# A change to a kernel

A Trainium2 kernel in raw Bass. Each change is traced through the code before it is run; then its result is given, and at the end why.

## The inputs

From the reference program:

~~~python
kernel_name = 'mk_seq_postln_d1_jaxref_r8_310f0e'
~~~

The reference program's inputs, by name, type and shape:

~~~text
L0_attn_x: float32 [16, 512, 128]
L0_attn_Wq: float32 [128, 128]
L0_attn_Wk: float32 [128, 128]
L0_attn_Wv: float32 [128, 128]
L0_attn_Wo: float32 [128, 128]
L0_attn_G1: float32 [128, 8]
L0_attn_G2: float32 [8, 128]
L0_attn_gamma: float32 [128]
L0_attn_beta: float32 [128]
L0_attn_theta: float32 [16, 1, 8]
L0_ffn_router_w: float32 [8, 128]
L0_ffn_rg: float32 [8, 128, 512]
L0_ffn_ru: float32 [8, 128, 512]
L0_ffn_rd: float32 [8, 512, 128]
L0_ffn_sg: float32 [128, 1024]
L0_ffn_su: float32 [128, 1024]
L0_ffn_sd: float32 [1024, 128]
~~~

## The kernel

This version passes the check below. Parts that the changes do not touch are left out, as marked.

~~~python
import concourse.bass as bass
from concourse import mybir
from contextlib import ExitStack
f32 = mybir.dt.float32
f32r = mybir.dt.float32r
bf16 = mybir.dt.bfloat16
i32 = mybir.dt.int32
u32 = mybir.dt.uint32
ALU = mybir.AluOpType
ACT = mybir.ActivationFunctionType
AX = mybir.AxisListType
P = 128
D = 128
B, S = 16, 512
NC = S // P
T = 64
NS = S // T - 1
H, HD = 16, 8
E, FR, FS = 8, 512, 1024
# ... lines 20 to 25 left out
LATE = 3
NB = 6
DIRECT = 10
EARLY = B - LATE
GROUPS = [(0, 4), (4, 4), (8, 2)]
EPS = 1e-5
# ... lines 32 to 36 left out
def build(nc, x, wqk, wvg, g1t, g2, wo, gamma, beta, theta, rwt, rg, ru, rd, sg, su, sd, out):
    x_v = x.rearrange("b (c p) d -> b p c d", p=P)
    out_v = out.rearrange("b (c p) d -> b p c d", p=P)
    ctx = ExitStack()
    with ctx:
        def sb(name, shape, dt=f32):
            return ctx.enter_context(nc.sbuf_tensor(name, shape, dt))
        def sem(name):
            return ctx.enter_context(nc.semaphore(name))
# ... lines 46 to 48 left out
        x1_d = nc.dram_tensor("x1_rows", [LATE, P, NC * D], f32, kind="Internal").ap()
        ident = sb("ident", [P, P])
        causal = sb("causal", [P, T])
        before = sb("before", [P, P], bf16)
# ... lines 53 to 58 left out
        minus_half = sb("minus_half", [P, 8])
# ... lines 60 to 68 left out
        rwt_s = sb("rwt_s", [P, E])
# ... lines 70 to 79 left out
        xhi = xgT_hi[:, 1, 0:2 * S].rearrange("p (i n) -> p i n", i=2)
        xlo = xgT_lo[:, 1, 0:2 * S].rearrange("p (i n) -> p i n", i=2)
# ... lines 82 to 84 left out
        QM = sb("QM", [P, 2, 2, 2, 4, P])
        Kt = sb("Kt", [P, 2, NC, 256])
        VP = sb("VP", [P, 2, NC, 512])
        EM = sb("EM", [P, 2, 2, 8, T])
# ... lines 89 to 100 left out
        x1T = sb("x1T", [P, S])
        st = sb("st", [P, NC, 6])
        mv = sb("mv", [P, NC, 2])
        mv2 = sb("mv2", [P, NC, 2])
        ve = sb("ve", [P, NC])
# ... lines 106 to 132 left out
        sd_s = flat_of(EM)[:, 0:FS].rearrange("p (f d) -> p f d", d=D)
# ... lines 134 to 143 left out
        hs = flat(he).rearrange("p (f n) -> p f n", n=S)
        hs_lo = [part[:, S * k:S * (k + 1)] for part in (flat(we_hi[:, 0]), flat(we_lo[:, 0]), xgT_hi[:, 0], xgT_lo[:, 0]) for k in (0, 1)]
        ac = flat(QM)[:, 0:NB * NC * P].rearrange("p (i c d) -> p i c d", i=NB, c=NC)
        x1t = sb("x1t", [P, 2, NC, D])
        expert = sb("expert", [P, 1])
        second = sb("second", [P, CT])
        share = sb("share", [P, 2, CT])
        goal_i = sb("goal_i", [P, 2, CT], i32)
        mv3 = sb("mv3", [P, NB, NC, 2])
        minus_mean = sb("minus_mean", [P, NB, NC])
        rs3 = sb("rs3", [P, NB, NC])
        shift = sb("shift", [P, NB, NC])
        EB2 = ctx.enter_context(nc.psum_tensor("energy_banks", [P, 2, 512], f32))
        banks = [ctx.enter_context(nc.psum_tensor(f"bank{i}", [P, 512], f32)) for i in range(6)]
        PB, OB, SBK, GB, UB = banks[0:2], banks[2], banks[3], banks[4], banks[5]
        EB = [EB2[:, 0], EB2[:, 1], GB, UB]
        ld_w = sem("weights_loaded"); ld_q = sem("wqk_loaded"); ld_g = sem("wv_g1_g2_loaded"); ld_t = sem("theta_loaded"); z_vp = sem("values_cleared"); z_qm = sem("q_by_head_cleared"); ld_x = sem("x_loaded"); c_pool = sem("pool_constants"); c_id = sem("identity")
        c_dve = sem("dve_constants"); c_sin = sem("table_ready"); c_g = sem("g1g2_product"); c_warm = sem("act_table_warm")
        pe_xT = sem("x_transposed")
        pe_qk = sem("qk_projected")
        pe_vg = sem("vg_projected")
        pe_kt = sem("k_by_token")
        pe_E = sem("energies")
        pe_S = sem("state_summed")
        pe_av0 = sem("first_block_out")
        pe_av = sem("attention_out")
        pe_wo = sem("wo_projected")
# ... lines 171 to 174 left out
        pe_dn = sem("shared_down")
        a_hh = sem("hidden_hi"); v_hl = sem("hidden_lo"); a_dT = sem("down_copied"); pe_dT = sem("down_turned_back")
        a_x1h = sem("x1hi_ready"); v_x1l = sem("x1lo_ready"); a_sf = sem("shared_silu"); v_h = sem("shared_hidden"); v_xs = sem("shared_added")
# ... lines 178 to 189 left out
        sp_x1 = sem("sums_stored"); xs_free = sem("sums_kept")
        e_ld = sem("expert_weights_loaded"); e_ldx = sem("expert_rows_loaded"); e_xT = sem("e_transposed"); e_gt = sem("e_gate"); e_gu = sem("e_up"); e_dn = sem("e_down")
        e_hi = sem("e_xhi"); e_lo = sem("e_xlo"); e_silu = sem("e_silu"); e_h = sem("e_hidden"); e_y = sem("e_copied")
        e_w = sem("e_weights_split"); s_ld = sem("shared_loaded"); sd_ld = sem("shared_down_loaded_again"); s_w = sem("shared_split")
        e_ix = sem("e_goal_steps"); e_goal = sem("e_goals")
        e_sc = (sem("e_scattered_even"), sem("e_scattered_odd"))
        m_ld = [sem(f"m_loaded{i}") for i in range(NB)]; m_st = [sem(f"m_stored{i}") for i in range(NB)]
        m_x1 = (sem("x1_loaded_even"), sem("x1_loaded_odd")); m_x1T = sem("m_x1_transposed"); m_a = sem("m_x1T_ready")
# ... lines 198 to 203 stand in the diff
        def last(n):
            return min(n, B - 1)
        def within(b, lo, hi):
            return lo <= b <= hi
        def stage1(eng, step, blocks=range(-1, B)):
            for b in blocks:
                step(b, b % 2)
        def shared_turn(b):
# ... lines 212 to 220 left out
        def position_bank(b):
            if no_ffn(b):
                return GB[:, 0:8 * NC]
            return SBK[:, P:P + 8 * NC]
        def stage2(eng, step):
            for e in range(E):
                step(e, e % 2)
        def stage3(eng, group):
            for g in range(LATE + 1):
                group(g)
        def late(i):
            return (B - 4, B - 3, B - 1)[i]
# ... lines 233 to 235 left out
        EARLY_SUMS = [m for m in range(B) if m not in [late(i) for i in range(LATE)]]
        JOBS = [[(m, False) for m in EARLY_SUMS[0:3]]]
        for g in range(1, LATE):
            JOBS.append([(late(g - 1), True)] + [(m, False) for m in EARLY_SUMS[5 * g - 2:5 * g + 3]])
        JOBS.append([(late(LATE - 1), True)])
        FIRST_JOB = [sum(len(x) for x in JOBS[:g]) for g in range(LATE + 1)]
# ... lines 242 to 244 left out
        def _(sp):
# ... lines 246 to 266 left out
            xg_r = xg_d.rearrange("(e p j) d -> e p j d", e=E, p=P)
            def step(b, par):
                if within(b, 0, 13):
# ... lines 270 to 273 left out
                if no_ffn(b) or b == B + 1:
# ... lines 275 to 279 left out
                    else:
                        n = [late(i) for i in range(LATE)].index(b - 2)
# ... lines 282 to 290 left out
                if within(b, -1, 14):
# ... lines 292 to 294 left out
                    for g2 in (0, 1):
                        need(sp, pe_E, 8 * b + 4 * g2 + 4)
                        for h in range(8):
                            rows = slice(16 * h, 16 * h + 16)
                            sp.dma_start(QM[rows, g2, :, :, h % 4].rearrange("p t c n -> p (t c) n"),
                                         QT[rows, 1 - par, g2].rearrange("p t (c n) -> p (t c) n", c=2)).then_inc(g_qm[g2], 16)
                if b == B:
                    sp.wait_ge(pe_av, 4 * B)
                    keep_sum(SPARE, DIRECT)
                    sp.dma_start(sd_s, sd.rearrange("(f p) d -> p f d", p=P)).then_inc(sd_ld, 16)
# ... lines 305 to 313 left out
            def step(e, par):
                if within(e, 0, E - 2):
# ... lines 316 to 319 left out
                if within(e, 0, E - 3):
# ... lines 321 to 325 left out
            def load_x1(n):
                need(sp, m_x1T, n - 2)
                sp.dma_start(x1t[:, 1 - n % 2].rearrange("p c d -> p (c d)"), x1_d[n - 1]).then_inc(m_x1[1 - n % 2], 16)
            def load_sums(n):
                if n < B:
                    need(sp, m_st[n % NB], 16 * (n // NB))
                    sp.dma_start(ac[:, n % NB].rearrange("p c d -> p (c d)"), sum_b[ALL_JOBS[n][0]]).then_inc(m_ld[n % NB], 16)
            sp.wait_ge(e_goal, E)
            sp.wait_ge(e_xT, 3 * E)
# ... lines 335 to 347 stand in the diff
                    sp.dma_start(out_v[m], ac[:, n % NB]).then_inc(m_st[n % NB], 16)
# ... lines 349 to 355 stand in the diff
            g.memset(ident[:], 0.0).then_inc(c_id, 1)
            gp.wait_ge(c_id, 1)
            g.affine_select(out=ident[:], in_=ident[:], compare_op=ALU.not_equal, fill=1.0, base=0,
                            pattern=[[-1, P]], channel_multiplier=1).then_inc(c_id, 1)
            g.memset(zeros[:], 0.0).then_inc(c_pool, 1)
            g.iota(pos_n, [[1, FINE]], base=0, channel_multiplier=0,
                   allow_small_or_imprecise_dtypes=True).then_inc(c_pool, 1)
            g.memset(bits[:], 1.0).then_inc(c_pool, 1)
            gp.wait_ge(c_pool, 3)
            g.affine_select(out=bits[:], in_=bits[:], compare_op=ALU.is_ge, fill=0.0, base=0,
                            pattern=[[-16, 8]], channel_multiplier=1).then_inc(c_pool, 1)
            gp.wait_ge(c_pool, 4)
# ... lines 368 to 373 left out
            g.memset(minus_half[:], -0.5).then_inc(c_pool, 1)
# ... lines 375 to 379 left out
            for n, rows in ((13, slice(0, T)), (14, slice(T, P))):
                gp.wait_ge(c_pool, n)
                g.affine_select(out=causal[rows], in_=causal[rows], compare_op=ALU.is_ge, fill=0.0, base=0,
                                pattern=[[1, T]], channel_multiplier=-1).then_inc(c_pool, 1)
            gp.wait_ge(c_pool, 15)
# ... lines 385 to 389 left out
            gp.wait_ge(c_pool, 17)
# ... lines 391 to 397 left out
            gp.wait_ge(c_dve, 25)
            g.memset(VP[:, 1], 0.0).then_inc(c_pool, 1)
            g.memset(empty[:], 0.0).then_inc(c_pool, 1)
            gp.wait_ge(c_pool, 23)
            g.memset(empty[:].rearrange("p (j w) -> p j w", w=RW)[:, :, D:D + 1], NOWHERE).then_inc(c_pool, 1)
            xg_r = xg_d.rearrange("(e p j) d -> e p (j d)", e=E, p=P)
            gp.wait_ge(ld_w, 4 * 16)
            def step(b, par):
                f = b + 1
                def first_rstd(n):
                    need(gp, v_ve, 2 * n - 1)
                    g.tensor_tensor(rs[:], ve[:], minus_half[:, 0:NC], ALU.pow).then_inc(g_r1, 1)
                if within(b, 1, B - 1):
                    first_rstd(b)
                if within(b, 1, B):
                    need(gp, v_ve, 2 * b)
                    g.tensor_tensor(rr[:, 1 - par], vq[:], minus_half[:].rearrange("p (a c) -> p a c", a=2),
                                    ALU.pow).then_inc(g_r2, 1)
                if within(b, -1, 14):
                    need(gp, ld_x, 16 * (f + 1))
                    need(gp, v_ln, 8 * (f - 1))
                    g.tensor_tensor(xb[:, 1 - par], xin[:, 1 - par], bet[:].unsqueeze(1).broadcast_to([P, NC, D]),
                                    ALU.add).then_inc(g_xb, 1)
                if b == 0:
                    gp.wait_ge(s_ld, 48)
                    for i in range(3):
                        hi, lo = (ws_hi[:, i], ws_lo[:, i]) if i < 2 else (flat(sd_hi), flat(sd_lo))
                        g.tensor_copy(hi, sraw[i]).then_inc(s_w, 1)
                        gp.wait_ge(s_w, 2 * i + 1)
                        g.tensor_tensor(lo, sraw[i], hi.bitcast(f32), ALU.subtract).then_inc(s_w, 1)
                if b in (0, 1):
                    gp.wait_ge(c_pool, 24)
                    gp.wait_ge(g_qm[1], P * (b + 1))
                    for e in range(b * E // 2, (b + 1) * E // 2):
                        gp.dma_start(xg_r[e], empty[:]).then_inc(g_sc, 16)
                if within(b, 2, B + 1):
                    need(gp, g_sc, P * (b - 1))
                    need(gp, v_slot, b - 1)
                    need(gp, v_e0, b - 1)
                    need(gp, v_tok, b - 1)
                    need(gp, a_tw, b - 1)
# ... lines 439 to 444 left out
            stage1(gp, step, range(-1, B + 2))
            gp.wait_ge(pe_vg, 2 * B)
            gp.wait_ge(pe_dn, SPARE + 1)
            def split(k, kp):
                for i in (0, 1):
                    need(gp, e_ld, 48 * (k + 1))
                    g.tensor_copy(we_hi[:, kp, i], wraw[:, kp, i]).then_inc(e_w, 1)
                    need(gp, e_w, 4 * k + 2 * i + 1)
                    g.tensor_tensor(we_lo[:, kp, i], wraw[:, kp, i], we_hi[:, kp, i].bitcast(f32),
                                    ALU.subtract).then_inc(e_w, 1)
            split(0, 0)
            gp.wait_ge(sp_x1, 16 * EARLY)
            gp.wait_ge(sp_x1b, rows_stored(B + 1))
            def step(e, par):
                if within(e, 0, E - 2):
                    split(e + 1, 1 - par)
                need(gp, e_goal, e + 1)
                need(gp, e_sc[1 - par], 8 * CT * (e + par))
                for n, (t0, cnt) in enumerate(GROUPS):
                    need(gp, e_y, 3 * e + n + 1)
                    for t in range(t0, t0 + cnt):
                        g.indirect_dma_start(out=sum_d, out_offset=bass.IndirectOffsetOnAxis(ap=goal_i[:, par, t:t + 1], axis=0),
                                             in_=ye[:, par, t, :], in_offset=None, bounds_check=NT - 1,
# ... lines 468 to 473 stand in the diff
                    need(gp, m_o, 4 * (n - NB + 1))
                    nc.gpsimd.tensor_tensor(rs3[:, i], ve[:], minus_half[:, 0:NC], ALU.pow).then_inc(m_r, 1)
                    need(gp, m_r, n + 1)
                    nc.gpsimd.tensor_tensor(shift[:, i], minus_mean[:, i], rs3[:, i], ALU.mult).then_inc(m_s, 1)
            stage3(gp, group)
        @block.scalar
        def _(act):
            a = nc.scalar
# ... lines 482 to 486 left out
            def silu(f, par, i):
# ... lines 488 to 491 left out
                a.activation(sq[:, i % 2], PB[i % 2][:], ACT.Silu).then_inc(a_silu, 1)
            def copy_out(b, c, par):
                need(act, pe_av, 4 * b + c + 1)
                need(act, pe_wo, b - 1)
                a.activation(oT[:, par, P * c:P * (c + 1)], OB[:, P * c:P * (c + 1)], ACT.Copy).then_inc(a_out, 1)
            def values(f, par, i):
                need(act, pe_vg, 2 * f + i + 1)
                need(act, pe_av, 4 * (f - 1))
                for c in (0, 1):
                    src = PB[i][:, 256 * c:256 * c + D].rearrange("p (j i d) -> p j i d", j=4, i=4)
                    a.activation(vp_view(par, 2 * i + c), src, ACT.Copy).then_inc(a_v, 1)
                need(act, v_y, f - 1)
                src = PB[i][:].rearrange("p (c n) -> p c n", c=2)[:, :, D:2 * D]
# ... lines 505 to 513 left out
            def hidden_hi(b, f, q=None):
                q = shared_turn(b) if q is None else q
                if q is not None:
                    n = 8 * q + f
                    need(act, v_h, n + 1)
                    if f == 0:
                        need(act, pe_dn, q)
                    a.activation(hs_hi[:, f], sf[:, n % SF], ACT.Copy).then_inc(a_hh, 1)
            def copy_down(q):
                need(act, pe_dn, q + 1)
                need(act, pe_dT, q)
                a.activation(down_T(q), UB[:], ACT.Copy).then_inc(a_dT, 1)
            def step(b, par):
                f, fp = b + 1, 1 - par
                front, core = within(b, -1, 14), within(b, 0, B - 1)
                if front:
                    need(act, pe_xT, f + 1)
                    need(act, pe_vg, 2 * f)
                    a.activation(xhi[:, 0], PB[0][:], ACT.Copy).then_inc(a_xhi, 1)
                if within(b, 2, B - 1):
                    need(act, pe_x1T, b - 1)
                    a.activation(x1T[:], PB[1][:], ACT.Copy).then_inc(a_x1T, 1)
                if 2 <= b <= DIRECT + 2:
                    need(act, a_x1T, b - 1)
                    a.activation(xhi[:, 1], x1T[:], ACT.Copy).then_inc(a_x1h, 1)
                if within(b, 1, B - 1):
# ... lines 540 to 577 left out
                if front:
                    for i in (0, 1):
                        need(act, pe_kt, 2 * f + i + 1)
                        need(act, pe_S, NS * (f - 1))
                        a.activation(Kt[:, fp, 2 * i:2 * i + 2], PB[i][:].rearrange("p (c n) -> p c n", c=2),
# ... lines 583 to 590 left out
                if within(b, 2, B - 1):
# ... lines 592 to 614 left out
            a.activation(x1T[:], PB[1][:], ACT.Copy).then_inc(a_x1T, 1)
            act.wait_ge(pe_again, 1)
            act.wait_ge(pe_up, 8 * RELOADED)
            a.activation(xhi[:, 1], OB[:], ACT.Copy).then_inc(a_x1h, 1)
# ... lines 619 to 623 left out
            a.activation(x1T[:], PB[1][:], ACT.Copy).then_inc(a_x1T, 1)
# ... lines 625 to 629 left out
            a.activation(xhi[:, 1], OB[:], ACT.Copy).then_inc(a_x1h, 1)
            for f in range(8):
                spread_silu(AGAIN, f)
            def split_late(r, n):
                need(act, m_x1T, n)
                a.activation(x1T[:], PB[1][:], ACT.Copy).then_inc(m_a, 1)
                need(act, m_a, n)
                need(act, pe_up, 8 * r)
                a.activation(xhi[:, 1], x1T[:], ACT.Copy).then_inc(a_x1h, 1)
            def step(e, par):
                def split(k, kp, groups):
                    for i in groups:
                        t0, n = GROUPS[i]
                        need(act, e_xT, 3 * k + i + 1)
                        if i == 0:
                            need(act, e_gu, 12 * (k - 1))
                        a.activation(xgT_hi[:, kp, P * t0:P * (t0 + n)], PB[(3 * kp + i) % 2][:, 0:P * n],
                                     ACT.Copy).then_inc(e_hi, 1)
# ... lines 648 to 654 left out
                last_one = e == E - 1
                if e == 0:
                    split(0, 0, (0, 1, 2))
                group(0)
                if within(e, 0, E - 2):
                    split(e + 1, 1 - par, (0, 1))
                group(1)
                if within(e, 0, E - 2):
                    split(e + 1, 1 - par, (2,))
                group(2)
                if last_one:
                    need(act, e_gu, 12 * E)
                    split_late(EARLY, 1)
            stage2(act, step)
            def group(g):
                r = EARLY + g
                def normed(n, cs=range(NC)):
                    i = n % NB
                    need(act, m_s, n + 1)
                    for c in cs:
                        a.activation(ac[:, i, c], ac[:, i, c], ACT.Identity, scale=rs3[:, i, c:c + 1],
                                     bias=shift[:, i, c:c + 1]).then_inc(m_o, 1)
                def shared_silu(f):
                    need(act, pe_gt, 8 * r + f + 1)
                    need(act, v_h, 8 * r + f - 1)
# ... lines 680 to 686 stand in the diff
                    if g > 0 and f in (0, 1):
                        normed(n - 1, (2 * f, 2 * f + 1))
                    if g > 0 and f in (3, 4):
                        normed(n, (2 * f - 6, 2 * f - 5))
                    if g > 0 and f in (5, 6):
                        normed(n + 1, (2 * f - 10, 2 * f - 9))
                if within(g, 0, LATE - 2):
                    split_late(r + 1, g + 2)
                for k in (range(n, n + 2) if g == 0 else range(n + 2, n + (5 if g < LATE - 1 else 6))):
                    normed(k)
            stage3(act, group)
        @block.vector
        def _(dve):
# ... lines 700 to 703 left out
            def link(ins):
                n_c[0] += 1
                ins.then_inc(c_dve, 1)
                dve.wait_ge(c_dve, n_c[0])
            dve.wait_ge(c_pool, 5)
            link(v.tensor_reduce(cosine[:], bits[:], AX.X, ALU.add))
            link(v.tensor_scalar(phase[:], cosine[:], 0.25, None, ALU.mult))
            for i in (0, 1):
                link(v.memset(shift_by[:, i], 0.25 * i))
            link(v.tensor_scalar(shift_by[:, :, 0:2 * COARSE], shift_by[:, :, 0:2 * COARSE], phase[:, 0:1], None, ALU.add))
            dve.wait_ge(ld_t, 16)
            for i in (0, 1):
                link(v.tensor_scalar(angle[:, COARSE * i:COARSE * (i + 1)], pos_n[:, 0:COARSE], theta_s[:, i:i + 1], float(FINE),
                                     ALU.mult, ALU.mult))
                link(v.tensor_scalar(angle[:, 2 * COARSE + FINE * i:2 * COARSE + FINE * (i + 1)], pos_n, theta_s[:, i:i + 1], None,
                                     ALU.mult))
            angles = angle[:].unsqueeze(1).broadcast_to([P, 2, PARTS])
            link(v.scalar_tensor_tensor(turns[:], angles, 0.15915494309189535, shift_by[:], ALU.mult, ALU.add))
            link(v.tensor_scalar(turns[:], turns[:], MAGIC, None, ALU.add))
            link(v.tensor_scalar(turns[:], turns[:], MAGIC, None, ALU.subtract))
            dve.wait_ge(ld_q, 16)
            link(v.tensor_copy(wqk_hi, sq[:, 0]))
            link(v.tensor_tensor(wqk_lo, sq[:, 0], wqk_hi.bitcast(f32), ALU.subtract))
            dve.wait_ge(a_xhi, 1)
            v.tensor_tensor(xlo[:, 0], PB[0][:], xhi[:, 0].bitcast(f32), ALU.subtract).then_inc(v_xlo, 1)
            for k, part in enumerate(TWO_PI):
                link(v.scalar_tensor_tensor(sines[:], turns[:], -part, angles if k == 0 else sines[:], ALU.mult, ALU.add))
            link(v.scalar_tensor_tensor(sines[:], shift_by[:], 6.283185307179586, sines[:], ALU.mult, ALU.add))
# ... lines 732 to 734 left out
            link(v.tensor_copy(sq[:, 1, D:2 * D], PB[1][:, 0:D]))
            link(v.tensor_copy(wvg_hi, sq[:, 1, 0:2 * D]))
            link(v.tensor_tensor(wvg_lo, sq[:, 1, 0:2 * D], wvg_hi.bitcast(f32), ALU.subtract))
# ... lines 738 to 743 left out
            link(v.tensor_tensor(by_place, coarse[0], fine[1], ALU.mult))
            link(v.tensor_tensor(products, coarse[1], fine[0], ALU.mult))
            link(v.tensor_tensor(table[:], table[:], KT[:, 0], ALU.add))
            dve.wait_ge(c_pool, 21)
            link(v.tensor_copy(before[:], before_f))
            def turn(f, fp, i):
# ... lines 750 to 757 left out
                v.tensor_tensor(dst, activated, angles, ALU.mult).then_inc(v_qk, 1)
            def mask(b, par, c, i):
                if within(b, 0, B - 1):
                    need(dve, pe_E, 8 * b + 2 * c + i + 1)
                    need(dve, pe_av, 4 * b + c - 1)
                    v.tensor_tensor(EM[:, c % 2, i], EB2[:, i].rearrange("p (h n) -> p h n", h=8),
                                    causal[:].unsqueeze(1).broadcast_to([P, 8, T]), ALU.mult).then_inc(v_mask, 1)
                    k = 2 * c + i
                    if k < NS:
                        need(dve, pe_S, NS * b + k + 1)
                        need(dve, pe_av, 4 * (b - 1) + (k + 1) // 2 + 1)
                        v.tensor_tensor(SM[:, k], SBK[:, 0:128], headmask[:].rearrange("p t n -> p (t n)"),
                                        ALU.mult).then_inc(v_S, 1)
            def shared_add(q, rows, bank=UB):
                if q <= SPARE:
                    need(dve, pe_dT, q + 1)
                else:
                    need(dve, pe_dn, q + 1)
                need(dve, xs_free, q + 1)
                v.tensor_tensor(xs[:, q % 2], rows, bank[:].rearrange("p (c d) -> p c d", c=NC), ALU.add).then_inc(v_xs, 1)
            def shared_hidden(b, f, q=None):
                q = shared_turn(b) if q is None else q
                if q is not None:
# ... lines 781 to 783 left out
                    v.tensor_tensor(sf[:, n % SF], sf[:, n % SF], UB[:], ALU.mult).then_inc(v_h, 1)
            def hidden_lo(b, f, q=None):
                q = shared_turn(b) if q is None else q
                if q is not None:
                    n = 8 * q + f
                    need(dve, a_hh, n + 1)
                    v.tensor_tensor(hs_lo[f], sf[:, n % SF], hs_hi[:, f].bitcast(f32), ALU.subtract).then_inc(v_hl, 1)
            def moments(src, dst, n, s_bn, s_ag):
                for c in range(NC):
                    v.bn_stats(st[:, c], src[:, c]).then_inc(s_bn, 1)
                need(dve, s_bn, 4 * n + 4)
                for c in range(NC):
                    v.bn_aggr(dst[:, c], st[:, c]).then_inc(s_ag, 1)
                need(dve, s_ag, 4 * n + 4)
            def scale_x1(b, buf):
# ... lines 799 to 801 left out
                for c in range(NC):
                    v.tensor_scalar(x1[:, buf, c, 0:D], s1[:, c], mv2[:, c, 0:1], rr[:, buf, 0, c:c + 1],
                                    ALU.subtract, ALU.mult).then_inc(v_x1, 1)
                v.tensor_scalar(x1[:, buf, :, D], x1[:, buf, :, D], 2.0 * S, None, ALU.add).then_inc(v_tok, 1)
            def gate_norm(b):
                need(dve, pe_wo, b)
                need(dve, a_th, 2 * b)
                v.scalar_tensor_tensor(y2[:].rearrange("p c d -> p (c d)"), th[:, (b - 1) % 2], 1.0, PB[0][:], ALU.add,
                                       ALU.mult).then_inc(v_y, 1)
                need(dve, v_y, b)
                moments(y2, mv, 2 * (b - 1), v_bn, v_ag)
                v.tensor_scalar(ve[:], mv[:, :, 1], 4 * EPS, None, ALU.add).then_inc(v_ve, 1)
            def centre(b):
                for c in range(NC):
                    v.scalar_tensor_tensor(wv[:, c], y2[:, c], mv[:, c, 0:1], gam[:], ALU.subtract,
                                           ALU.mult).then_inc(v_ln, 1)
            def add_input(b):
# ... lines 819 to 821 left out
                for c in range(NC):
                    v.scalar_tensor_tensor(s1[:, c], wv[:, c], rs[:, c:c + 1], xb[:, (b - 1) % 2, c], ALU.mult,
                                           ALU.add).then_inc(v_ln, 1)
            def second_moments(b):
                need(dve, v_ln, 8 * b)
                moments(s1, mv2, 2 * (b - 1) + 1, v_bn, v_ag)
                v.tensor_scalar(vq[:, 0], mv2[:, :, 1], EPS, None, ALU.add).then_inc(v_M2, 1)
            def mean_square(b):
# ... lines 830 to 832 left out
                v.tensor_tensor(vq[:, 1], vq[:, 1], mv2[:, :, 1], ALU.mult).then_inc(v_M2, 1)
                need(dve, v_M2, 3 * (b - 1) + 3)
                v.tensor_scalar(vq[:, 1], vq[:, 1], EPS_RMS, None, ALU.add).then_inc(v_ve, 1)
            def copy_logits(b):
                need(dve, pe_lg, b - 1)
                v.tensor_copy(lg[:].rearrange("p c e -> p (c e)"), PB[1][:, 0:8 * NC]).then_inc(v_lg, 1)
# ... lines 839 to 846 left out
            def choices(b, par):
                R = 9 * (b - 2)
                v.tensor_tensor(gap[:], m8[:, :, 0], m8[:, :, 1], ALU.subtract).then_inc(v_rt, 1)
                need(dve, v_rt, R + 9)
                v.tensor_tensor(gapr[:], gap[:], rr[:, par, 1], ALU.mult).then_inc(v_gap, 1)
# ... lines 852 to 856 left out
                v.tensor_tensor(mb[:], oh[:, 0:NC], oh[:, NC:2 * NC], ALU.add).then_inc(v_M, 1)
            def read_positions(b):
                need(dve, pe_pos, b - 1)
                posb = position_bank(b).rearrange("p (c e) -> p c e", c=NC)
                v.tensor_scalar(over[:], posb, float(CAP), FAR, ALU.is_ge, ALU.mult).then_inc(v_P, 1)
                v.tensor_tensor(slotv[:], posb, eoff[:], ALU.add).then_inc(v_pos, 1)
            def slots(b, par):
                v.tensor_reduce(seen_f[:], mb[:].rearrange("p c e -> p e c"), AX.X, ALU.add).then_inc(v_P, 1)
                need(dve, v_P, 4 * (b - 2) + 2)
                need(dve, v_pos, b + 1)
                v.tensor_tensor(slotv[:], slotv[:], over[:], ALU.add).then_inc(v_P, 1)
                v.tensor_tensor(seen[:], seen[:], seen_f[:], ALU.add).then_inc(v_M, 1)
                need(dve, v_P, 4 * (b - 2) + 3)
                v.tensor_copy(x1[:, par, :, D + 1], ixf[:, 0]).then_inc(v_e0, 1)
                for k in (0, 1):
                    v.tensor_tensor(pick[:, NC * k:NC * (k + 1)], oh[:, NC * k:NC * (k + 1)], slotv[:],
                                    ALU.mult).then_inc(v_M, 1)
                need(dve, v_M, 6 * (b - 2) + 6)
                v.tensor_reduce(slotf[:], pick[:], AX.X, ALU.add).then_inc(v_P, 1)
                need(dve, v_P, 4 * (b - 2) + 4)
                v.tensor_scalar(slot[:, par], slotf[:], float(SLOTS), None, ALU.min).then_inc(v_slot, 1)
            def step(b, par):
# ... lines 879 to 888 left out
                if within(b, 0, 14):
                    need(dve, a_xhi, f + 1)
                    need(dve, pe_vg, 2 * f)
                    v.tensor_tensor(xlo[:, 0], PB[0][:], xhi[:, 0].bitcast(f32), ALU.subtract).then_inc(v_xlo, 1)
# ... lines 893 to 899 left out
                if 2 <= b <= DIRECT + 2:
                    need(dve, a_x1h, b - 1)
                    v.tensor_tensor(xlo[:, 1], x1T[:], xhi[:, 1].bitcast(f32), ALU.subtract).then_inc(v_x1l, 1)
# ... lines 903 to 957 left out
            def spread_hidden(r, f):
# ... lines 959 to 961 left out
                if f == 0:
                    need(dve, pe_dn, r)
                v.tensor_tensor(hs[:, f], sf[:, f % 2], (UB[:], EB2[:, 1])[f % 2], ALU.mult).then_inc(v_h, 1)
            def rows_lo(r):
                need(dve, a_x1h, r + 1)
                v.tensor_tensor(xlo[:, 1], OB[:], xhi[:, 1].bitcast(f32), ALU.subtract).then_inc(v_x1l, 1)
# ... lines 968 to 982 left out
            shared_add(SPARE, x1t[:, 0], PB[0])
# ... lines 984 to 1001 left out
            def step(e, par):
                def goals(k, kp):
                    need(dve, e_ldx, 16 * (k + 1))
                    v.tensor_scalar(second[:], xg[:, kp, :, D + 1], expert[:, 0:1], 2.0, ALU.is_equal,
                                    ALU.mult).then_inc(e_ix, 1)
                    need(dve, e_ix, 4 * k + 1)
                    v.scalar_tensor_tensor(second[:], second[:], 1.0, xg[:, kp, :, D + 2], ALU.subtract,
                                           ALU.mult).then_inc(e_ix, 1)
                    v.tensor_scalar(expert[:], expert[:], 1.0, None, ALU.add).then_inc(e_ix, 1)
                    need(dve, e_ix, 4 * k + 3)
                    v.tensor_scalar(share[:, kp], second[:], 0.5, 0.5, ALU.mult, ALU.add).then_inc(e_ix, 1)
# ... lines 1013 to 1015 left out
                def split(k, kp, groups):
                    for i in groups:
                        t0, n = GROUPS[i]
                        need(dve, e_hi, 3 * k + i + 1)
                        if i == 0:
                            need(dve, e_gu, 12 * (k - 1))
                        cols = slice(P * t0, P * (t0 + n))
                        v.tensor_tensor(xgT_lo[:, kp, cols], PB[(3 * kp + i) % 2][:, 0:P * n],
                                        xgT_hi[:, kp, cols].bitcast(f32), ALU.subtract).then_inc(e_lo, 1)
                def group(n):
                    hp = (n + par) % 2
                    for f in range(4):
                        k = 12 * e + 4 * n + f
                        w = P * GROUPS[n][1]
                        need(dve, e_silu, k + 1)
                        need(dve, e_gu, k + 1)
                        if f == 0:
# ... lines 1033 to 1038 stand in the diff
                    if n == 0:
                        need(dve, e_sc[par], 8 * CT * (e - par))
                    v.tensor_tensor(ye[:, par, t0:t0 + cnt], (OB, SBK)[(n + par) % 2][:, 0:P * cnt].rearrange("p (t d) -> p t d", t=cnt),
                                    share[:, par, t0:t0 + cnt].unsqueeze(2).broadcast_to([P, cnt, D]), ALU.mult).then_inc(e_y, 1)
                goals(e, par)
                if e == 0:
                    split(0, 0, (0, 1, 2))
                    shared_add(AGAIN, x1[:, 0, :, 0:D])
                group(0)
                if within(e, 0, E - 2):
                    split(e + 1, 1 - par, (0, 1))
                group(1)
                if within(e, 0, E - 2):
                    split(e + 1, 1 - par, (2,))
# ... lines 1053 to 1058 stand in the diff
                r = EARLY + g
                def stats(n):
                    need(dve, m_ld[n % NB], 16 * (n // NB + 1))
                    need(dve, m_ag, 4 * n)
                    for c in range(NC):
                        v.bn_stats(st[:, c], ac[:, n % NB, c]).then_inc(m_bn, 1)
                def spread(n):
                    i = n % NB
                    need(dve, m_bn, 4 * n + 4)
                    need(dve, m_s, n - NB + 1)
                    for c in range(NC):
                        v.bn_aggr(mv3[:, i, c], st[:, c]).then_inc(m_ag, 1)
                    need(dve, m_ag, 4 * n + 4)
                    need(dve, m_r, n)
                    v.tensor_scalar(minus_mean[:, i], mv3[:, i, :, 0], -1.0, None, ALU.mult).then_inc(m_ve, 1)
                    v.tensor_scalar(ve[:], mv3[:, i, :, 1], EPS, None, ALU.add).then_inc(m_ve, 1)
                def hidden(f):
                    n = 8 * r + f
                    need(dve, a_sf, n + 1)
                    need(dve, pe_up, n + 1)
                    if f == 0:
                        need(dve, pe_dn, r)
                    v.tensor_tensor(hs[:, f], sf[:, f % 2], (UB[:], EB2[:, 1])[f % 2], ALU.mult).then_inc(v_h, 1)
                def split(n, r):
                    need(dve, a_x1h, r + 1)
                    v.tensor_tensor(xlo[:, 1], x1T[:], xhi[:, 1].bitcast(f32), ALU.subtract).then_inc(v_x1l, 1)
                def added(r, n):
                    need(dve, pe_dn, r + 1)
# ... lines 1087 to 1096 stand in the diff
                        hidden(f)
                    if g > 0 and f == 0:
                        stats(n)
                    if g > 0 and f == 1:
                        spread(n)
                    if within(g, 1, LATE - 1) and f in (2, 5):
                        stats(n + 1 + f // 5)
                    if within(g, 1, LATE - 1) and f in (3, 6):
                        spread(n + 1 + f // 6)
                if within(g, 0, LATE - 2):
                    split(g + 1, r + 1)
# ... lines 1108 to 1112 left out
        def _(pe):
# ... lines 1114 to 1119 left out
            def project(f, i):
# ... lines 1121 to 1135 left out
                three(PB[bank][:], wqk_hi[:, cols], wqk_lo[:, cols], xhi[:, 0], xlo[:, 0]).then_inc(pe_qk, 1)
            def down_by_column(q, parts):
                for f in parts:
# ... lines 1139 to 1141 left out
                    t.matmul(UB[:], sd_hi[:, f], hs_hi[:, f], start=(f == 0), stop=False)
                    t.matmul(UB[:], sd_hi[:, f], hs_lo[f], start=False, stop=False)
                    ins = t.matmul(UB[:], sd_lo[:, f], hs_hi[:, f], start=False, stop=(f == 7))
                    if f == 7:
                        ins.then_inc(pe_dn, 1)
            def down_back(q, bank):
                need(pe, a_dT, q + 1)
                for c in range(NC):
                    ins = t.transpose(bank[:, P * c:P * (c + 1)], down_T(q)[:, P * c:P * (c + 1)], ident[:])
                ins.then_inc(pe_dT, 1)
            def attend(b, par, c, s):
# ... lines 1153 to 1162 left out
                for half in (0, 1):
                    if k > 0:
                        t.matmul(OB[T * half:T * half + T, tok], SM[:, k - 1, T * half:T * half + T],
                                 QT[:, par, c // 2, half, P * (c % 2) + T * s:P * (c % 2) + T * (s + 1)], start=True, stop=False)
                for i in range(4):
                    for j in range(4):
                        h = 4 * j + i
                        ins = t.matmul(OB[32 * j:32 * j + 32, tok], VP[keys, par, c, 32 * h:32 * h + 32],
                                       EM[keys, c % 2, h % 8 // 4, h // 8 * 4 + h % 4], start=(k == 0 and i == 0), stop=(i == 3))
                ins.then_inc((pe_av0, pe_av)[s], 1)
            def step(b, par):
                f, fp = b + 1, 1 - par
                front, core = within(b, -1, 14), within(b, 0, B - 1)
                back, route = within(b, 1, B), within(b, 2, B + 1)
                def energies(c):
# ... lines 1178 to 1182 left out
                    for t2 in (0, 1):
                        for s in (0, 1):
                            tok = slice(T * s, T * (s + 1))
                            for r in (0, 1):
                                rows = slice(64 * r, 64 * r + 64)
                                ins = t.matmul(EB2[T * s:T * (s + 1), r, 256 * t2:256 * t2 + 256],
                                               KT[rows, par, t2, P * c + T * s:P * c + T * (s + 1)],
                                               QM[rows, c // 2, t2, c % 2, :, tok], start=True, stop=True)
                                if t2 == 1 and s == 1:
                                    ins.then_inc(pe_E, 1)
                def state(c, i):
# ... lines 1194 to 1203 left out
                    for half in (0, 1):
                        for j in (0, 1):
                            ins = t.matmul(SBK[64 * j:64 * j + 64, T * half:T * half + T],
# ... lines 1207 to 1209 left out
                    ins.then_inc(pe_S, 1)
                def shared_pair(f, q=None):
# ... lines 1212 to 1223 left out
                    three(GB[:], ws_hi[:, 0, ff], ws_lo[:, 0, ff], xhi[:, 1], xlo[:, 1]).then_inc(pe_gt, 1)
# ... lines 1225 to 1227 left out
                    three(UB[:], ws_hi[:, 1, ff], ws_lo[:, 1, ff], xhi[:, 1], xlo[:, 1]).then_inc(pe_up, 1)
# ... lines 1229 to 1242 left out
                if front:
                    need(pe, ld_x, 16 * (f + 1))
                    need(pe, a_kt, 2 * f)
                    for c in range(NC):
                        ins = t.transpose(PB[0][:, P * c:P * (c + 1)], xin[:, fp, c], ident[:])
                    ins.then_inc(pe_xT, 1)
                if b == -1:
                    pe.wait_ge(ld_g, 3 * 16)
                    t.matmul(PB[1][:, 0:D], g1t_s, g2_s, start=True, stop=True).then_inc(c_g, 1)
# ... lines 1252 to 1280 left out
                if front:
                    for i in (0, 1):
# ... lines 1283 to 1285 left out
                        for c in (0, 1):
                            tok = slice(P * (2 * i + c), P * (2 * i + c + 1))
                            ins = three_r(PB[i][:, 256 * c:256 * c + 256], tok)
                        ins.then_inc(pe_vg, 1)
                part(3, 0)
                shared_pair(5)
                if front:
                    need(pe, v_qk, 4 * f + 4)
                    for i in (0, 1):
                        need(pe, a_v, 4 * f + 2 * i + 2)
                        need(pe, a_th, 2 * f + i + 1)
                        for c in (0, 1):
                            for half in (0, 1):
                                ins = t.transpose(PB[i][:, 256 * c + P * half:256 * c + P * half + P],
                                                  KT[:, fp, half, P * (2 * i + c):P * (2 * i + c + 1)], ident[:])
                        ins.then_inc(pe_kt, 1)
# ... lines 1302 to 1309 left out
            def turn_x1(b, par):
# ... lines 1311 to 1313 left out
                for c in range(NC):
                    ins = t.transpose(PB[1][:, P * c:P * (c + 1)], x1[:, par, c, 0:D], ident[:])
                ins.then_inc(pe_x1T, 1)
            def project_out(b):
# ... lines 1318 to 1322 left out
                for c in range(NC):
                    ins = t.matmul(PB[0][:, P * c:P * (c + 1)], oT[:, (b - 1) % 2, P * c:P * (c + 1)], wo_s[:],
                                   start=True, stop=True)
                ins.then_inc(pe_wo, 1)
            def logits(b):
                need(pe, a_x1T, b - 1)
                need(pe, a_silu, 4 * last(b + 1) + 2)
                for c in range(NC):
                    ins = t.matmul(PB[1][:, 8 * c:8 * c + 8], x1T[:, P * c:P * (c + 1)], rwt_s[:], start=True, stop=True)
                ins.then_inc(pe_lg, 1)
# ... lines 1333 to 1353 left out
            def spread_pair(r, f):
# ... lines 1355 to 1362 left out
                three((GB[:], EB2[:, 0])[f % 2], ws_hi[:, 0, ff], ws_lo[:, 0, ff], xhi[:, 1], xlo[:, 1]).then_inc(pe_gt, 1)
# ... lines 1364 to 1369 left out
                three((UB[:], EB2[:, 1])[f % 2], ws_hi[:, 1, ff], ws_lo[:, 1, ff], xhi[:, 1], xlo[:, 1]).then_inc(pe_up, 1)
            def spread_down(r, cs):
                need(pe, v_h, 8 * r + 7)
                need(pe, sd_ld, 16)
                for c in cs:
                    for f in range(8):
                        if c == 0 and f == 7:
                            need(pe, v_h, 8 * (r + 1))
                        ins = t.matmul(UB[:, P * c:P * (c + 1)], hs[:, f, P * c:P * (c + 1)], sd_s[:, f],
                                       start=(f == 0), stop=(f == 7))
                if NC - 1 in cs:
                    ins.then_inc(pe_dn, 1)
            def turn_again(k, rows):
                need(pe, a_x1h, RELOADED + k)
                need(pe, v_x1l, RELOADED + k)
                for c in range(NC):
                    ins = t.transpose(OB[:, P * c:P * (c + 1)], rows[:, c, 0:D], ident[:])
                ins.then_inc(pe_again, 1)
# ... lines 1388 to 1398 left out
            down_back(SPARE, PB[0])
# ... lines 1400 to 1412 left out
            def turn_late(n):
                need(pe, m_x1[1 - n % 2], 16 * ((n + 1) // 2 + 1))
                for c in range(NC):
                    ins = t.transpose(PB[1][:, P * c:P * (c + 1)], x1t[:, 1 - n % 2, c], ident[:])
                ins.then_inc(m_x1T, 1)
            def step(e, par):
                def turn_rows(k, kp, groups):
                    need(pe, e_ldx, 16 * (k + 1))
                    for i in groups:
# ... lines 1422 to 1424 left out
                        for c in range(n):
                            ins = t.transpose(PB[bank][:, P * c:P * (c + 1)], xg[:, kp, t0 + c, 0:D], ident[:])
                        ins.then_inc(e_xT, 1)
                def gate_up(n):
# ... lines 1429 to 1433 left out
                    for f in range(4):
                        need(pe, e_h, 12 * e + 4 * n + f - 1)
                        ff = slice(P * f, P * (f + 1))
                        for gu in (0, 1):
                            if e == 0 and n == 0 and f == 1 and gu == 1:
                                pe.wait_ge(v_xs, EARLY)
                            three(EB[2 * gu + f % 2][:, 0:w], we_hi[:, par, gu, ff], we_lo[:, par, gu, ff],
                                  xgT_hi[:, par, cols], xgT_lo[:, par, cols]).then_inc((e_gt, e_gu)[gu], 1)
                def down(n):
# ... lines 1443 to 1445 left out
                    for c in range(GROUPS[n][1]):
                        for f in range(4):
                            ins = t.matmul((OB, SBK)[hp][:, P * c:P * (c + 1)], he[:, hp, f, P * c:P * (c + 1)],
                                           wd[:, par, f], start=(f == 0), stop=(f == 3))
                    ins.then_inc(e_dn, 1)
# ... lines 1451 to 1456 left out
                if within(e, 0, E - 2):
                    turn_rows(e + 1, 1 - par, (0, 1))
                gate_up(1)
                if within(e, 0, E - 2):
# ... lines 1461 to 1463 left out
                if e == E - 1:
# ... lines 1465 to 1468 left out
            pe.wait_ge(e_h, 12 * E)
            def group(g):
                r = EARLY + g
                if g == LATE:
                    return
                need(pe, a_x1h, r + 1)
                need(pe, v_x1l, r + 1)
                for f in range(8):
# ... lines 1477 to 1479 left out
                    three((GB[:], EB2[:, 0])[f % 2], ws_hi[:, 0, ff], ws_lo[:, 0, ff], xhi[:, 1], xlo[:, 1]).then_inc(pe_gt, 1)
                    need(pe, v_h, n - 1)
                    if f == 0:
                        need(pe, v_xs, r)
                    three((UB[:], EB2[:, 1])[f % 2], ws_hi[:, 1, ff], ws_lo[:, 1, ff], xhi[:, 1], xlo[:, 1]).then_inc(pe_up, 1)
                if within(g, 0, LATE - 2):
                    turn_late(g + 2)
                need(pe, v_h, 8 * r + 7)
                for c in range(NC):
                    for f in range(8):
                        if c == 0 and f == 7:
# ... lines 1491 to 1497 stand in the diff
    import concourse.bacc as _bacc
    from concourse import mybir as _mybir
    from concourse.bass_utils import run_bass_kernel_spmd as _run
    d = {k.split("_", 2)[2]: _np.ascontiguousarray(_np.asarray(v)) for k, v in inputs.items() if k != "L0_attn_x"}
    x = _np.ascontiguousarray(_np.asarray(inputs["L0_attn_x"]))
    def doubled(w):
        w = w.reshape(D, 2, H // 2, 1, HD)
        return _np.broadcast_to(w, (D, 2, H // 2, 2, HD)).reshape(D, 2 * P)
# ... lines 1506 to 1518 left out
~~~

## The check

Each version is built for the chip and then run in the instruction-level simulator with its race detector on. The run must end, and the outputs must be finite and agree with the reference within bounds. A version can fail by a data race, a semaphore race, a deadlock, NaN or inf, wrong values, a read of memory that it has not written, or a refusal by the build. The simulator fills memory that was never written with NaN and refuses most reads of bytes that still belong to an earlier tile.

## Change 1, to the kernel above

~~~diff
--- before.py
+++ after.py
@@ -198,6 +198,7 @@
         pe_again = sem("rows_turned_again")
         m_s = sem("m_shift"); sp_x1b = sem("x1_stored")
         m_bn = sem("m_stats"); m_ag = sem("m_moments"); m_ve = sem("m_variance_eps"); m_r = sem("m_rstd"); m_o = sem("m_normed")
+        pe_dl = sem("last_down_by_chunk"); m_la = sem("last_added"); m_ol = sem("last_normed")
         def need(eng, s, value):
             if value > 0:
                 eng.wait_ge(s, value)
@@ -335,13 +336,18 @@
             sp.wait_ge(v_xs, EARLY)
             load_x1(1)
             load_x1(2)
+            load_x1(3)
             sp.wait_ge(e_sc[0], 16 * CT * E // 2)
             sp.wait_ge(e_sc[1], 16 * CT * E // 2)
             for n in range(NB):
                 load_sums(n)
             def group(g):
-                if within(g, 1, LATE - 2):
-                    load_x1(g + 2)
+                if g == LATE:
+                    n = FIRST_JOB[g]
+                    for c in range(NC):
+                        sp.wait_ge(m_ol, c + 1)
+                        sp.dma_start(out_v[late(LATE - 1)][:, c], ac[:, n % NB, c]).then_inc(m_st[n % NB], 16)
+                    return
                 for k, (m, is_late) in enumerate(JOBS[g]):
                     n = FIRST_JOB[g] + k
                     need(sp, m_o, 4 * (n + 1))
@@ -349,7 +355,7 @@
                     load_sums(n + NB)
             stage3(sp, group)
             for i in range(NB):
-                sp.wait_ge(m_st[i], 16 * len(range(i, B, NB)))
+                sp.wait_ge(m_st[i], 16 * len(range(i, B, NB)) + 16 * (NC - 1) * (i == (B - 1) % NB))
         @block.gpsimd
         def _(gp):
             g = nc.gpsimd
@@ -468,6 +474,13 @@
                                              oob_is_err=False, compute_op=ALU.add).then_inc(e_sc[par], 16)
             stage2(gp, step)
             def group(g):
+                if g == LATE:
+                    n = FIRST_JOB[g]
+                    need(gp, m_o, 4 * (n - NB + 1))
+                    for c in range(NC):
+                        need(gp, m_ve, 2 * n + c + 1)
+                        nc.gpsimd.tensor_tensor(rs3[:, n % NB, c:c + 1], ve[:, c:c + 1], minus_half[:, 0:1], ALU.pow).then_inc(m_r, 1)
+                    return
                 for n in range(FIRST_JOB[g], FIRST_JOB[g] + len(JOBS[g])):
                     i = n % NB
                     need(gp, m_ve, 2 * (n + 1))
@@ -680,7 +693,6 @@
                     a.activation(sf[:, f % 2], (GB[:], EB2[:, 0])[f % 2], ACT.Silu).then_inc(a_sf, 1)
                 n = FIRST_JOB[g]
                 if g == LATE:
-                    normed(n)
                     return
                 for f in range(8):
                     shared_silu(f)
@@ -1033,6 +1045,9 @@
                             need(dve, e_dn, 3 * e + n - 1)
                         v.tensor_tensor(he[:, hp, f, 0:w], sq[:, f % 2, 0:w], EB[2 + f % 2][:, 0:w],
                                         ALU.mult).then_inc(e_h, 1)
+                def late_rows_lo():
+                    need(dve, a_x1h, EARLY + 1)
+                    v.tensor_tensor(xlo[:, 1], x1T[:], xhi[:, 1].bitcast(f32), ALU.subtract).then_inc(v_x1l, 1)
                 def rows(n):
                     t0, cnt = GROUPS[n]
                     need(dve, e_dn, 3 * e + n + 1)
@@ -1053,6 +1068,8 @@
                 rows(0)
                 group(2)
                 rows(1)
+                if e == E - 1:
+                    late_rows_lo()
                 rows(2)
             stage2(dve, step)
             def group(g):
@@ -1087,10 +1104,28 @@
                     need(dve, m_ld[n % NB], 16 * (n // NB + 1))
                     v.tensor_tensor(ac[:, n % NB], ac[:, n % NB], UB[:].rearrange("p (c d) -> p c d", c=NC), ALU.add).then_inc(v_xs, 1)
                     need(dve, v_xs, r + 1)
+                def last_rows(n):
+                    i = n % NB
+                    need(dve, m_ld[i], 16 * (n // NB + 1))
+                    need(dve, m_ag, 4 * n)
+                    need(dve, m_s, n)
+                    for c in range(NC):
+                        need(dve, pe_dl, c + 1)
+                        v.tensor_tensor(ac[:, i, c], ac[:, i, c], UB[:, P * c:P * (c + 1)], ALU.add).then_inc(m_la, 1)
+                        need(dve, m_la, c + 1)
+                        v.bn_stats(st[:, c], ac[:, i, c]).then_inc(m_bn, 1)
+                        need(dve, m_bn, 4 * n + c + 1)
+                        v.bn_aggr(mv3[:, i, c], st[:, c]).then_inc(m_ag, 1)
+                        need(dve, m_ag, 4 * n + c + 1)
+                        v.tensor_scalar(ve[:, c:c + 1], mv3[:, i, c, 1:2], EPS, None, ALU.add).then_inc(m_ve, 1)
+                        need(dve, m_r, n + c + 1)
+                        v.tensor_scalar(ac[:, i, c], ac[:, i, c], mv3[:, i, c, 0:1], rs3[:, i, c:c + 1],
+                                        ALU.subtract, ALU.mult).then_inc(m_ol, 1)
                 n = FIRST_JOB[g]
-                if g == 0:
-                    split(0, r)
-                else:
+                if g == LATE:
+                    last_rows(n)
+                    return
+                if g > 0:
                     added(r - 1, n)
                 for f in range(8):
                     if g < LATE:
@@ -1491,7 +1526,10 @@
                             need(pe, v_h, 8 * (r + 1))
                         ins = t.matmul(UB[:, P * c:P * (c + 1)], hs[:, f, P * c:P * (c + 1)], sd_s[:, f],
                                        start=(f == 0), stop=(f == 7))
-                ins.then_inc(pe_dn, 1)
+                    if g == LATE - 1:
+                        ins.then_inc(pe_dl, 1)
+                if g < LATE - 1:
+                    ins.then_inc(pe_dn, 1)
             stage3(pe, group)
 def kernel(**inputs):
     import numpy as _np
~~~

### Trace

1. The hunks, in order.
- Semaphores `pe_dl`, `m_la` and `m_ol` are new.
- SP issues `load_x1(3)` before the `e_sc` waits. Its last group stores four chunks as `m_ol` rises.
- The final `m_st` wait gains 48 on one slot.
- GpSimd's last group does four one-column `pow` operations on `ve` and `rs3` and writes no `shift`.
- ACT's last `normed(n)` is gone.
- DVE gets `late_rows_lo` before `rows(2)` at e = 7 and loses `split(0, r)` at g = 0.
- DVE's last group becomes `last_rows`, chunk by chunk out of `UB`.
- PE at g = 2 increments `pe_dl` after each column chunk of `UB` and no longer raises `pe_dn`.

2. Numbers. The late batches are 12, 13 and 15, so `EARLY_SUMS` has 13 entries and `JOBS` has sizes 3, 6, 6, 1. `FIRST_JOB` is [0, 3, 9, 15], so the last job is n = 15 in slot 15 % 6 = 3. Slot 3 serves n = 3, 9 and 15. Its stores add 16 + 16 + 4·16 = 96, and the final wait is 48 + 48 = 96. These agree.

3. Does `load_x1(3)` overwrite rows still in use? It writes `x1t[:, 0]`, which `load_x1(1)` filled, and waits `m_x1T` ≥ 1. That count comes from `turn_late(1)`, whose transposes read that half. `turn_late(1)` waits `m_x1[0]` ≥ 32 and `turn_late(3)` waits 48, and `load_x1(3)` is issued only after `m_x1T` ≥ 1, so its increment cannot meet the first wait. The DRAM store of batch 15's rows is in an omitted part. GpSimd waits `sp_x1b` before it splits later experts' weights, but PE's wait on those weights is also omitted, so that chain is only partly visible.

4. Can this early wait deadlock? SP stands at `m_x1T` ≥ 1 before `load_sums`. PE's `turn_late(1)` needs `load_x1(1)`, already issued, and its own queue. No printed wait on that path needs `load_sums`. The exact place of the call in PE's e = 7 step is left out.

5. `late_rows_lo`: does it destroy expert 7's tokens? `xlo[:, 1]` is columns 512 to 1023 of `xgT_lo[:, 1]`, and expert 7 has par = 1, so the bytes do coincide. The wait is `a_x1h` ≥ 14. ACT raises that in `split_late(EARLY, 1)`, which follows `need(act, e_gu, 12 * E)`. All 96 gate/up pairs have then finished reading, so the write is safe. ACT's `split_late` needs nothing from `rows(2)`, and DVE has already finished `group(2)`, so `e_h` reaches 96 without `rows(2)`.

6. The removed `split(0, r)` is replaced by that one increment of `v_x1l`, so the count stays 14, 15, 16. `x1T` is next rewritten after `m_x1T` ≥ 2. PE issues that transpose after waiting `v_x1l` ≥ 14, so the DVE read is complete by then.

7. PE may now enter group 0 before `rows(2)` ends. It first waits `e_h` ≥ 96 and then writes `GB`, `UB` and `EB2`, while `rows(2)` reads `OB` or `SBK`. DVE's `hidden` writes `hs`, over `he`, only after `rows(2)` waited for the last `e_dn`. No overlap here.

8. `last_rows` counters before n = 15: `m_bn` 60, `m_ag` 60, `m_ve` 30, `m_r` 15.
- For c = 0 the waits are `m_la` 1, `m_bn` 61, `m_ag` 61, GpSimd's `m_ve` 31, then DVE's `m_r` 16.
- For c = 3 they are 4, 64, 64, 34 and 19.
- Each has exactly one increment that can bring it there.
- `m_s` ≥ 15 on entry shows that the old `ve`, read by job 14's `pow`, is finished with.
- `rs3[:, 3]` was last read by `normed(9)`. GpSimd waits `m_o` ≥ 40, which is ten jobs of four, and so covers it.

9. Operands: the two-scalar `tensor_scalar` has two fp32 [P, 1] scalars from SBUF, a legal pair. `rs3` and `mv3` chunks are written before their reads. GpSimd touches SBUF only. `ac[:, 3]` is loaded for n = 15 after `m_st[3]` ≥ 32, and DVE waits `m_ld[3]` ≥ 48. The sequence is subtract the mean, then multiply by the reciprocal root, the same result as the former scale and shift.

10. Does any wait still expect `pe_dn` = 16? In the printed lines `hidden` at g = 2 needs 15, which g = 1 supplies. `added(r - 1, n)` is no longer reached for g = 3. Nothing printed starves.

11. `UB` chunk by chunk. PE runs `for c in range(NC)` with eight matmuls into `UB[:, P * c:P * (c + 1)]`, then `ins.then_inc(pe_dl, 1)`. DVE runs `need(dve, pe_dl, c + 1)` and reads `UB[:, P * c:P * (c + 1)]`. `UB` is `banks[5]`, [128, 512] fp32 = 2048 bytes, a single bank.

12. Is PE held between chunks? At c = 0, f = 7 it waits `v_h` ≥ 128. For c = 1, 2, 3 no printed wait exists, and none mentions `m_la`. After `pe_dl` = 1, DVE reads columns 0 to 127 on all 128 partitions while PE writes columns 128 to 255 of the same bank and quadrants. The bytes differ. Yet the Trainium skill's page "PSUM — Partial Sum Buffer" says that TensorE writing and VectorE reading one bank and quadrant together collide even at disjoint columns, and that guarding must be by bank, not by address.

13. Before the change, `added` waited for `pe_dn` after the last chunk, so the bank was quiet when read. That order is gone for the final rows. A similar shape may exist in `copy_out`, which reads `OB` by chunk, but the waits at the head of `attend` are omitted, so it proves nothing either way. The first matmul with `start` also clears the bank's bits only, not data, so the values in chunk 0 would stand without the collision.

14. Weighing: counters, slots, load order and arithmetic hold. The one open access is DVE's read of `UB` chunk c against PE's unguarded writes of the later chunks, on all four quadrants, for c = 0 to 2. A checker that orders PSUM by bank should report a conflict there. One that goes by bytes would let the version through. The forecast is a bank conflict in `UB`, with considerable doubt.

Verdict before the run: it fails with a data race (chance of passing: 45 in 100).

### Result

The version failed with a data race.

~~~text
PsumBankConflict: PSUM bank conflict (core 0): DVE READ(bank5) and the earlier PE WRITE(bank5) both use PSUM bank 7, partitions 0-31, and nothing orders them: the earlier instruction is PE instruction #6313 and engine DVE is only synchronized with PE instructions through #6289.
Prior Instruction I-15415 :  PE Matmult out=[dt.float32@bank5_set+384:[[512, 128], [1, 128]]] in=[dt.float32@EM_set+896:[[2048, 128], [1, 128]], dt.float32@he_set+3968:[[4096, 128], [1, 128]]] start_tensor_calc=False stop_tensor_calc=True tile_size=(128, 128) tile_position=(0, 0)  update:S[last_down_by_chunk]++1
Current Instruction I-7350 : DVE TensorTensor wait:S[last_down_by_chunk]>=1 out=[dt.float32@QM_set+1536:[[4096, 128], [1, 128]]] in=[dt.float32@QM_set+1536:[[4096, 128], [1, 128]], dt.float32@bank5_set:[[512, 128], [1, 128]]] op=AluOpType.add  update:S[last_added]++1
~~~

## Trying a fix

Steps 11 to 14 found it. DVE's `m_la` add reads chunk 0 of `bank5` (`UB`, PSUM bank 7). PE #6313 ends chunk 3 at `bank5_set+384`. DVE is synchronized only through #6289, 24 matmuls earlier, chunk 0's end. Each chunk needs its own bank.

~~~diff
--- before.py
+++ after.py
@@ -1112,5 +1112,5 @@
                     for c in range(NC):
                         need(dve, pe_dl, c + 1)
-                        v.tensor_tensor(ac[:, i, c], ac[:, i, c], UB[:, P * c:P * (c + 1)], ALU.add).then_inc(m_la, 1)
+                        v.tensor_tensor(ac[:, i, c], ac[:, i, c], (UB, GB, OB, SBK)[c][:, P * c:P * (c + 1)], ALU.add).then_inc(m_la, 1)
                         need(dve, m_la, c + 1)
                         v.bn_stats(st[:, c], ac[:, i, c]).then_inc(m_bn, 1)
@@ -1525,5 +1525,6 @@
                         if c == 0 and f == 7:
                             need(pe, v_h, 8 * (r + 1))
-                        ins = t.matmul(UB[:, P * c:P * (c + 1)], hs[:, f, P * c:P * (c + 1)], sd_s[:, f],
+                        ins = t.matmul((UB, GB, OB, SBK)[c if g == LATE - 1 else 0][:, P * c:P * (c + 1)],
+                                       hs[:, f, P * c:P * (c + 1)], sd_s[:, f],
                                        start=(f == 0), stop=(f == 7))
                     if g == LATE - 1:
~~~

PE writes each final chunk to a bank of its own, and DVE reads it only after that chunk's `pe_dl`. `GB` is free by `v_h` ≥ 8r + 7, through `a_sf`; expert 7's reads of `OB` and `SBK` precede `hidden` in DVE's queue. No count changes. What remains is a fault in the tail that the first one hid: the one-column operations or the four stores. Passing is likely. Chance of passing: 88 in 100.

The patched version passed the check.

The run confirms that the chunked add in `UB`, `GB`, `OB` and `SBK` passes the check; the patched version was not run on a chip. The patch cures the fault and keeps the chunk-by-chunk overlap, adding no wait. It gives up only three more banks, idle by then. A bank for each chunk is one cure, not a necessity: PE could instead wait for `m_la` before each next chunk, which would order the accesses but give up the overlap of PE's matmuls with DVE's add. The fault in the tail that the try spoke of as hidden did not show in the run. Its two hunks, the PE write and the DVE read, were tested only together. No other printed place is shown to need mending.

## Why change 1 failed

The deciding rule is that PSUM accesses of two engines must be ordered by bank and quadrant. The Trainium skill's page "PSUM — Partial Sum Buffer" states it for disjoint columns too. Before the change, the single `pe_dn` after the last chunk kept the bank quiet when `added` read it. By that page a chip would be harmed where the two accesses overlap in time: status 1004 and mostly wrong data for the reader. The failing version was not run on a chip.

The trace in hindsight. Step 12 decided it: no wait on PE between chunks, and a guard that must be by bank although the columns differ. Step 13 correctly named what had protected the rows before.

Recounted, these hold: slot 3 stores 96 against a wait of 96; `m_x1[0]` waits 32 and 48; `v_h` 128; `m_bn` 61 to 64; `m_ve` 31 to 34; `m_r` 16 to 19. The patched version leaves all of them as they were, and it passes.

Step 14's doubt, that a checker "that goes by bytes would let the version through", is settled: this one objects by bank and partitions 0-31. Steps 3 and 4 rested partly on left-out lines (the store of batch 15's rows, the place of `turn_late(1)`), and step 13 left `copy_out` open for the same reason.

To carry over. When one completion signal over a PSUM result is split into per-chunk signals so that another engine can start early, check whether the chunks share a bank and quadrant with writes still to come that do not wait for the read; disjoint columns do not make the overlap safe.
